# A change to a kernel

A Trainium2 kernel in raw Bass. Each change is traced through the code before it is run; then its result is given, and at the end why.

## The inputs

The reference program's inputs, by name, type and shape:

~~~text
L0_attn_x: float32 [4, 1024, 256]
L0_attn_l_q1: float32 [8]
L0_attn_l_k1: float32 [8]
L0_attn_l_q2: float32 [8]
L0_attn_l_k2: float32 [8]
L0_attn_wq: float32 [512, 256]
L0_attn_wk: float32 [512, 256]
L0_attn_wv: float32 [256, 256]
L0_attn_wo: float32 [256, 256]
L0_ffn_router_weight: float32 [8, 256]
L0_ffn_router_bias: float32 [8]
L0_ffn_gate_up_proj: float32 [8, 256, 512]
L0_ffn_gate_up_proj_bias: float32 [8, 512]
L0_ffn_down_proj: float32 [8, 256, 256]
L0_ffn_down_proj_bias: float32 [8, 256]
~~~

## The kernel

This version passes the check below. Parts that the changes do not touch are left out, as marked.

~~~python
import math
from contextlib import ExitStack
import concourse.bass as bass
from concourse import mybir
F32 = mybir.dt.float32
F32R = mybir.dt.float32r
BF16 = mybir.dt.bfloat16
U32 = mybir.dt.uint32
I32 = mybir.dt.int32
ALU = mybir.AluOpType
ACT = mybir.ActivationFunctionType
AX = mybir.AxisListType
B, S, D = 4, 1024, 256
NH, DH = 8, 32
T = B * S
E, I, LIMIT, ALPHA = 8, 256, 7.0, 1.702
L_INIT = 0.8 - 0.6 * math.exp(-0.3 * 1)
LN_EPS, RMS_EPS = 1e-5, 1e-6
GROUP = DH // NH
P = 128
HC = D // P
CH = 512
CT = CH // P
NCH = T // CH
QT = S // P
MASKED = -1.0e30
QKT = 2 * 2 * NH * DH // P
NIT = B * NH // 2
STEPS = 2 * 2 * QT
NQ = 2 * QT
TOP_K = 2
SLOT_TILES = T * TOP_K // P + E
KB_UNIT = 4
def credited(it, per, event):
    return (it + 1) * per + event + 1
ORDER = [q for pair in zip(range(QT // 2, QT), range(QT // 2)) for q in pair]
USES = 2 * 3 * QT // 2
SLOTS = 3
def query(n):
    return n % NQ // QT, ORDER[n % QT]
def uses(n):
    first = 3 * (n // 2)
    return [(first, [0]), (first + 1, [1])] if n % 2 == 0 else [(first + 2, [0, 1])]
# ... lines 44 to 55 stand in the diff
            return where.enter_context(nc.sbuf_tensor(name, shape, dt))
        def sem(name):
            return ctx.enter_context(nc.semaphore(name))
        q_parts = nc.dram_tensor("q_parts", (NIT, 2, P, S), F32, kind="Internal").ap()
        k_parts = nc.dram_tensor("k_parts", (NIT, 2, P, S), F32, kind="Internal").ap()
# ... lines 61 to 67 stand in the diff
        ident = sb("ident", [P, P])
        identb = sb("identb", [P, P], BF16)
# ... lines 70 to 76 stand in the diff
        lam_s = sb("lam_s", [P, 8])
        neg_lam = lam_s[:, 6:7]
        wo_sb = sb("wo_sb", [P, HC, D])
        gu_sb = sb("gu_sb", [P, HC, E, 2 * I])
        dn_sb = sb("dn_sb", [P, HC, E, D])
        gub_sb = sb("gub_sb", [P, E, 2 * I])
        dnb_sb = sb("dnb_sb", [P, E, D])
        weight = sb("weight", [P, T // P, TOP_K])
        slot_of = sb("slot_of", [P, T // P, TOP_K], U32)
# ... lines 86 to 90 left out
        with ExitStack() as ph:
# ... lines 92 to 95 left out
            before = sb("before", [P, E, E], where=ph)
# ... lines 97 to 110 left out
            XN = [sb(f"XN{h}", [P, CT, D], where=ph) for h in range(2)]
# ... lines 112 to 132 left out
            v_ready = sem("v_ready")
# ... lines 134 to 149 left out
            with nc.Block() as block:
# ... lines 151 to 373 left out
                def _(act):
# ... lines 375 to 377 left out
                    act.sem_inc(v_ready, 8)
                    def deviation(b, h):
                        b, h = b + h // 2, h % 2
                        act.wait_ge(var_ready, credited(b, 2, h))
                        nc.scalar.activation(sd[:], ve[:], ACT.Sqrt).then_inc(std_ready, 1)
                    def turned_rows(b, h):
                        b, h = b + h // 2, h % 2
                        act.wait_ge(v_bank, credited(b, 8, 4 * h + 3 - 8))
                        for c in range(HC):
                            act.wait_ge(xnT_bank, credited(b, 4, 2 * h + c))
                            nc.scalar.copy(XNT[h][:, c, :], tbank[c]).then_inc(xnT_ready, 1)
                    def batch(b, more):
                        for h in range(2):
                            for i in range(QKT):
                                act.wait_ge(qk_bank, credited(b, 2 * QKT, h * QKT + i))
                                act.wait_ge(parts_stored[i % 4], 16 * (4 * b + 2 * h + i // 4 + 1))
                                scale = 1.0 / math.sqrt(DH) if i < QKT // 2 else 1.0
                                nc.scalar.mul(PARTS[i % 4][:, 0, :], qkbank[i % 4], scale).then_inc(hi_ready, 1)
                                if i == 2 and (more or h == 0):
                                    deviation(b, h + 1)
                            if more or h == 0:
# ... lines 399 to 406 stand in the diff
                        batch(b, True)
                    batch(B - 1, False)
# ... lines 409 to 413 left out
                def _(pe):
# ... lines 415 to 422 left out
                    def turn_rows(b, h):
                        b, h = b + h // 2, h % 2
                        pe.wait_ge(xn_ready, credited(b, 2, h))
                        for c in range(HC):
                            pe.wait_ge(xnT_ready, credited(b, 4, 2 * h + c - 2))
                            for i in range(CT):
                                last = nc.tensor.transpose(tbank[c][:, i * P:(i + 1) * P],
                                                           XN[h][:, i, c * P:(c + 1) * P], ident[:])
                            last.then_inc(xnT_bank, 1)
                    def batch(b, more):
                        for h in range(2):
                            pe.wait_ge(xnT_ready, credited(b, 4, 2 * h + 1))
                            for i in range(QKT):
# ... lines 436 to 439 left out
                                last.then_inc(qk_bank, 1)
                            if more or h == 0:
                                turn_rows(b, h + 1)
                            for i in range(CT):
                                pe.wait_ge(logits_ready, credited(b, 8, 4 * h + i - 2))
                                for c in range(HC):
                                    last = nc.tensor.matmul(vbank[i % 2][:, 0:D + E],
                                                            XNT[h][:, c, i * P:(i + 1) * P], wv_sb[:, c, :],
                                                            start=(c == 0), stop=(c == HC - 1))
                                last.then_inc(v_bank, 1)
# ... lines 450 to 454 left out
                    pe.wait_ge(chosen_ready, B)
# ... lines 456 to 459 left out
        with ExitStack() as ph:
            Qs = [sb(f"Qs{u}", [P, 2, S], F32R, where=ph) for u in range(2)]
            Ks = [sb(f"Ks{u}", [P, 2, S], F32R, where=ph) for u in range(2)]
# ... lines 463 to 469 stand in the diff
            row_slot = [sb(f"row_slot{u}", [P, TOP_K], U32, where=ph) for u in range(2)]
            rec = sb("rec", [P, NQ], where=ph)
            coef = sb("coef", [P, NQ], where=ph)
            qk_loaded = [sem(f"qk_loaded{u}") for u in range(2)]
            vj_ready = sem("vj_ready")
            d1_kept = sem("d1_kept")
            rows_loaded = [sem(f"rows_loaded{u}") for u in range(2)]
            row_slot_ready = sem("row_slot_ready")
            scatter_begun = sem("scatter_begun")
            rows_sorted = [sem(f"rows_sorted{u}") for u in range(2)]
            scored = sem("scored")
            maxed = sem("maxed")
            exped = sem("exped")
            rec_done = sem("rec_done")
            coef_done = sem("coef_done")
            combined = sem("combined")
            turned = sem("turned")
# ... lines 487 to 493 stand in the diff
                @block.sync
                def _(sp):
                    def load(it, u):
                        sp.wait_ge(scored, credited(it, USES, (USES // 2) * (u + 1) - 1 - USES))
                        rows = slice(u * 2 * DH, (u + 1) * 2 * DH)
                        for g in range(4):
                            qp = q_parts[it, g % 2, rows, :].rearrange("(m d) t -> d m t", m=2)
                            kp = k_parts[it, g // 2, rows, :].rearrange("(m d) t -> d m t", m=2)
                            sp.dma_start(Qs[u][g * DH:(g + 1) * DH, :, :].bitcast(F32), qp
# ... lines 503 to 516 stand in the diff
                                 gu.rearrange("(c p) e n -> p c (e n)", p=P)).then_inc(ew_loaded, 16)
                    sp.dma_start(dn_sb[:].rearrange("p c e n -> p c (e n)"),
                                 dn.rearrange("(c p) e n -> p c (e n)", p=P)).then_inc(ew_loaded, 16)
                    sp.dma_start(gub_sb[:], gub.partition_broadcast(P)).then_inc(ew_loaded, 16)
                    sp.dma_start(dnb_sb[:], dnb.partition_broadcast(P)).then_inc(ew_loaded, 16)
# ... lines 522 to 564 stand in the diff
                    if k >= len(uses(n)):
                        return
                    use, maps = uses(n)[k]
                    if n % QT == 0 and k == 0:
                        nc.tensor.wait_ge(qk_loaded[head], 16 * 8 * (it + 1))
                    nc.tensor.wait_ge(exped, credited(it, STEPS, last_step(use - SLOTS)))
                    N = (q + 1) * P
                    for m in maps:
                        at = slot[use % SLOTS][:, CH:] if len(maps) > 1 and m else slot[use % SLOTS]
                        for c0 in range(0, N, CH):
                            c1 = min(c0 + CH, N)
                            nc.tensor.matmul(at[:, c0:c1], Qs[head][:, m, q * P:(q + 1) * P],
                                             Ks[head][:, m, c0:c1], start=True, stop=(c1 < N))
                        last = nc.tensor.matmul(at[:, N - P:N], identb[:], maskb[:], start=False, stop=True)
                    last.then_inc(scored, 1)
                def turn(it, n, k):
# ... lines 581 to 594 stand in the diff
                        nc.tensor.wait_ge(vj_ready, credited(it, 2, head))
                    if n % 4 == 0:
# ... lines 597 to 604 stand in the diff
                                ob[DH * g:DH * (g + 1), (n % 4) * P:(n % 4 + 1) * P], Vj[head][:, kb, :],
# ... lines 606 to 632 stand in the diff
                    step = 2 * n + m
                    N = (q + 1) * P
                    use, maps = [x for x in uses(n) if m in x[1]][0]
                    at = slot[use % SLOTS][:, CH:] if len(maps) > 1 and m else slot[use % SLOTS]
# ... lines 637 to 644 stand in the diff
                                         bias=nmax[:, step:step + 1], scale=1.0,
                                         accum_out=dsum[head][:, q, m:m + 1]).then_inc(exped, 1)
                def turn_out(it, n, k):
# ... lines 648 to 689 stand in the diff
                        return
                    use, maps = uses(n)[k]
                    N = (query(n)[1] + 1) * P
                    step = 2 * n + maps[0]
                    src = slot[use % SLOTS][:, 0:N]
                    if len(maps) > 1:
                        src = slot[use % SLOTS][:].rearrange("p (m n) -> p m n", m=2)[:, :, 0:N]
# ... lines 697 to 699 left out
                def inverse(it, n):
                    it, n = it + n // NQ, n % NQ
                    head, q = query(n)
                    nc.vector.wait_ge(exped, credited(it, STEPS, 2 * n + 1))
                    nc.vector.reciprocal(rec[:, n:n + 1], dsum[head][:, q, 1:2]).then_inc(rec_done, 1)
                def ratio(it, n):
                    it, n = it + n // NQ, n % NQ
                    head, q = query(n)
                    nc.vector.wait_ge(rec_done, credited(it, NQ, n))
                    nc.vector.scalar_tensor_tensor(out=coef[:, n:n + 1], in0=dsum[head][:, q, 0:1],
                                                   scalar=neg_lam, in1=rec[:, n:n + 1], op0=ALU.mult,
                                                   op1=ALU.mult).then_inc(coef_done, 1)
                def combine(it, n):
                    it, n = it + n // NQ, n % NQ
                    N = (query(n)[1] + 1) * P
                    nc.vector.wait_ge(coef_done, credited(it, NQ, n))
# ... lines 716 to 746 left out
        with ExitStack() as ph:
# ... lines 748 to 778 left out
            with nc.Block() as block:
# ... lines 780 to 891 left out
                def store(it, n):
                    if not there(it, n):
                        return
                    it, u = it + n // 2, n % 2
                    nc.scalar.wait_ge(y_ready, seen(it, u))
                    nc.scalar.dma_start(ys_v[it, u], ys[u][:]).then_inc(y_stored[u], 16)
# ... lines 898 to 930 left out
                def activate(it, n):
# ... lines 932 to 943 left out
                    nc.vector.scalar_tensor_tensor(out=act_in[u][:], in0=up[u][:], scalar=1.0, in1=glu[u][:],
                                                   op0=ALU.add, op1=ALU.mult).then_inc(act_ready, 1)
                def output(it, n, experts_of):
# ... lines 947 to 952 left out
                    nc.vector.scalar_tensor_tensor(out=ys[u][:], in0=ybank[u][:, 0:D], scalar=0.5,
                                                   in1=dnb_sb[:, bass.ds(e, 1), :].rearrange("p o n -> p (o n)"),
                                                   op0=ALU.mult, op1=ALU.add).then_inc(y_ready, 1)
                @block.vector
                def _(dve):
# ... lines 958 to 962 left out
                    def step(it, n, e):
                        activate(it, n)
                        hidden(it, n + 1, e)
                        output(it, n - 1, e)
# ... lines 967 to 992 stand in the diff
            ms_ready = sem("ms_ready")
            root_ready = sem("root_ready")
            recip_ready = sem("recip_ready")
            on_ready = sem("on_ready")
            on_turned = sem("on_turned")
            onT_ready = sem("onT_ready")
            att_bank = sem("att_bank")
            ff_half = sem("ff_half")
            ff_ready = sem("ff_ready")
            ft_ready = sem("ft_ready")
            silu_ready = sem("silu_ready")
# ... lines 1004 to 1021 stand in the diff
                        sp.wait_ge(res_ready, credited(b, 2, h))
# ... lines 1023 to 1035 stand in the diff
                    for h in range(2):
                        store(B - 1, h)
                    for h in range(2):
                        sp.wait_ge(stored[h], 16 * (B + 1))
                @block.gpsimd
                def _(pool):
                    pool.sem_inc(picked, 4)
                    with pool.Fori(0, B) as b:
                        for h in range(2):
                            pool.wait_ge(ff_ready, credited(b, 2, h - 2))
                            c = b * QT + h * CT
                            nc.gpsimd.tensor_copy(yslot[h][:], slot_of[:, bass.ds(c, CT), :]).then_inc(picked, 1)
                            nc.gpsimd.tensor_copy(yw[h][:], weight[:, bass.ds(c, CT), :]).then_inc(picked, 1)
                            pool.wait_ge(picked, credited(b, 4, 2 * h + 1))
                            pool.sem_inc(gather_begun, 1)
                            for i in range(CT):
                                for k in range(TOP_K):
                                    pool.indirect_dma_start(
# ... lines 1054 to 1059 stand in the diff
                            if more or h == 0:
                                first(b + (h + 1) // 2, (h + 1) % 2)
                            second(b, h)
                    first(0, 0)
                    with eng.Fori(0, B - 1) as b:
                        batch(b, True)
# ... lines 1066 to 1087 stand in the diff
                                    n = t * HC + c
                                    last = nc.tensor.transpose(tbank[k][:, n * P:(n + 1) * P],
                                                               On[:, k * HT + t, c * P:(c + 1) * P], ident[:])
                            last.then_inc(on_turned, 1)
                        pe.wait_ge(gated, credited(b, 2, h - 1))
                        for k in range(2):
                            pe.wait_ge(onT_ready, credited(b, 4, 2 * h + k))
                            for t in range(HT):
                                for c in range(HC):
                                    last = nc.tensor.matmul(wbank[k][:, t * D:(t + 1) * D],
# ... lines 1098 to 1121 stand in the diff
                    def turned_out(b, h):
                        act.wait_ge(att_bank, credited(b, 4, 2 * h - 1))
                        for k in range(2):
                            act.wait_ge(on_turned, credited(b, 4, 2 * h + k))
                            nc.scalar.copy(OnT[:, k * HT:(k + 1) * HT, :, :].rearrange("p t c n -> p (t c n)"),
                                           tbank[k]).then_inc(onT_ready, 1)
# ... lines 1128 to 1141 left out
                def _(dve):
                    for s in (on_ready, d1_step):
                        dve.sem_inc(s, 4)
                    for s in (summed, ms_ready, recip_ready, ff_half, ff_ready, silu_ready, gated, res_ready):
                        dve.sem_inc(s, 2)
                    def normalise(b, h):
# ... lines 1148 to 1166 stand in the diff
                        for i in range(CT):
                            last = nc.vector.tensor_scalar(ff[h][:, i, :], yg[h][:, i, 0, :], yw[h][:, i, 0:1],
                                                           None, ALU.mult)
                        last.then_inc(ff_half, 1)
                        dve.wait_ge(ff_half, credited(b, 2, h))
                        for i in range(CT):
                            last = nc.vector.scalar_tensor_tensor(
                                out=ff[h][:, i, :], in0=yg[h][:, i, 1, :], scalar=yw[h][:, i, 1:2],
                                in1=ff[h][:, i, :], op0=ALU.mult, op1=ALU.add)
                        last.then_inc(ff_ready, 1)
                        dve.wait_ge(root_ready, credited(b, 2, h))
                        nc.vector.reciprocal(root[:], root[:]).then_inc(recip_ready, 1)
# ... lines 1179 to 1192 stand in the diff
                                                       op0=ALU.add, op1=ALU.mult).then_inc(silu_ready, 1)
                        dve.wait_ge(silu_ready, credited(b, 2, h))
                        for k in range(2):
                            dve.wait_ge(att_bank, credited(b, 4, 2 * h + k))
                            part = ft[h][:, k * HT:(k + 1) * HT, :].rearrange("p t d -> p (t d)")
                            last = nc.vector.tensor_tensor(part, part, wbank[k][:], ALU.mult)
                        last.then_inc(gated, 1)
                        dve.wait_ge(gated, credited(b, 2, h))
                        dve.wait_ge(xr_loaded[h], 16 * (b + 1))
                        nc.vector.tensor_tensor(ff[h][:], ft[h][:], xr[h][:], ALU.add).then_inc(res_ready, 1)
# ... lines 1203 to 1232 left out
~~~

## The check

Each version is built for the chip and then run in the instruction-level simulator with its race detector on. The run must end, and the outputs must be finite and agree with the reference within bounds. A version can fail by a data race, a semaphore race, a deadlock, NaN or inf, wrong values, a read of memory that it has not written, or a refusal by the build. The simulator fills memory that was never written with NaN and refuses most reads of bytes that still belong to an earlier tile.

## Change 1, to the kernel above

~~~diff
--- before.py
+++ after.py
@@ -44,12 +44,16 @@
 def last_step(use):
     pair, k = divmod(use, 3)
     return 4 * pair + [0, 1, 3][k]
+def gathers(n):
+    return [(n - 5) // 4] if n % 4 == 1 else []
 def units(n):
-    q = query(n)[1]
-    first = sum(-(-(query(i)[1] + 1) // KB_UNIT) for i in range(n))
-    blocks = list(range(q + 1))
-    return [(first + k, blocks[KB_UNIT * k:KB_UNIT * (k + 1)]) for k in range(-(-(q + 1) // KB_UNIT))]
-UNITS = units(NQ - 1)[-1][0] + 1
+    count = sum(-(-(query(i)[1] + 1) // KB_UNIT) for i in range(n))
+    first = count + sum(len(gathers(i)) for i in range(n))
+    blocks = list(range(query(n)[1] + 1))
+    return [(first + k, count + k, blocks[KB_UNIT * k:KB_UNIT * (k + 1)])
+            for k in range(-(-len(blocks) // KB_UNIT))]
+UNITS = units(NQ - 1)[-1][1] + 1
+FILLS = UNITS + 4
 def build(nc, x, wqk, wv, wo, lam, rw, rb, gu, gub, dn, dnb, out):
     with ExitStack() as ctx:
         def sb(name, shape, dt=F32, where=ctx):
@@ -61,7 +65,6 @@
         xn_dram = nc.dram_tensor("xn_dram", (T, D), F32, kind="Internal").ap()
         xs_dram = nc.dram_tensor("xs_dram", (SLOT_TILES * P, D), F32, kind="Internal").ap()
         ys_dram = nc.dram_tensor("ys_dram", (SLOT_TILES * P, D), F32, kind="Internal").ap()
-        o_dram = nc.dram_tensor("o_dram", (B * NH, P, S), F32, kind="Internal").ap()
         bank = [ctx.enter_context(nc.psum_tensor(f"bank{i}", [P, 2 * CH], F32)) for i in range(3)]
         bank6 = ctx.enter_context(nc.psum_tensor("bank6", [P, CH], F32))
         bank7 = ctx.enter_context(nc.psum_tensor("bank7", [P, CH], F32))
@@ -70,7 +73,7 @@
         maskb = sb("maskb", [P, P], BF16)
         zerob = sb("zerob", [P, CH], BF16)
         gather4 = sb("gather4", [P, DH])
-        V_all = sb("V_all", [P, B * QT, D])
+        VO = sb("VO", [P, NIT, QT, 2 * DH])
         d1_all = sb("d1_all", [P, B * NH, QT])
         lam_in = sb("lam_in", [P, 4, NH])
         lam_w = sb("lam_w", [P, 2, NH])
@@ -399,8 +402,9 @@
                                 turned_rows(b, h + 1)
                             for i in range(CT):
                                 act.wait_ge(v_bank, credited(b, 8, 4 * h + i))
-                                nc.scalar.copy(V_all[:, bass.ds(b * QT + h * CT + i, 1), :],
-                                               vbank[i % 2][:, 0:D].unsqueeze(1)).then_inc(v_ready, 1)
+                                nc.scalar.copy(VO[:, bass.ds(b * (NH // 2), NH // 2), h * CT + i, :],
+                                               vbank[i % 2][:, 0:D].rearrange("p (j d) -> p j d", d=2 * DH)
+                                               ).then_inc(v_ready, 1)
                     deviation(0, 0)
                     turned_rows(0, 0)
                     with act.Fori(0, B - 1) as b:
@@ -463,7 +467,7 @@
             Vj = [sb(f"Vj{u}", [P, QT, DH], where=ph) for u in range(2)]
             Pr = [sb(f"Pr{i}", [P, 2, S], where=ph) for i in range(4)]
             AT = [sb(f"AT{i}", [P, CH], where=ph) for i in range(4)]
-            Ob = [sb(f"Ob{u}", [P, S], where=ph) for u in range(2)]
+            Ob = [sb(f"Ob{i}", [P, CH], where=ph) for i in range(2)]
             dsum = [sb(f"dsum{u}", [P, QT, 2], where=ph) for u in range(2)]
             nmax = sb("nmax", [P, 2 * NQ], where=ph)
             rows = [sb(f"rows{u}", [P, D], where=ph) for u in range(2)]
@@ -487,7 +491,6 @@
             turned_out = sem("turned_out")
             pv_done = sem("pv_done")
             o_out = sem("o_out")
-            o_stored = [sem(f"o_stored{u}") for u in range(2)]
             slot = bank
             tb, ob = bank6, bank7
             with nc.Block() as block:
@@ -503,14 +506,6 @@
                                          ).then_inc(qk_loaded[u], 16)
                             sp.dma_start(Ks[u][g * DH:(g + 1) * DH, :, :].bitcast(F32), kp
                                          ).then_inc(qk_loaded[u], 16)
-                    def store(it, u):
-                        sp.wait_ge(o_out, credited(it, 4, 2 * u + 1))
-                        src = Ob[u][:].rearrange("p (c s n) -> p s c n", s=2, n=P)
-                        dst = o_dram[it * 2 + u].rearrange("p (s c n) -> p s c n", s=2, n=P)
-                        for s in range(2):
-                            sp.dma_start(dst[:, 1 - s], src[:, s]).then_inc(o_stored[u], 16)
-                    for u in range(2):
-                        sp.sem_inc(o_stored[u], 32)
                     for u in range(2):
                         load(0, u)
                     sp.dma_start(gu_sb[:].rearrange("p c e n -> p c (e n)"),
@@ -522,43 +517,37 @@
                     with sp.Fori(0, NIT - 1) as it:
                         for u in range(2):
                             load(it + 1, u)
-                            store(it, u)
-                    for u in range(2):
-                        store(NIT - 1, u)
-                    for u in range(2):
-                        sp.wait_ge(o_stored[u], 32 * (NIT + 1))
                 @block.gpsimd
                 def _(pool):
                     pool.sem_inc(vj_ready, 2)
                     pool.sem_inc(d1_kept, 2)
                     xn_v = xn_dram.rearrange("(t p) d -> t p d", p=P)
-                    with pool.Fori(0, B) as b:
-                        with pool.Fori(0, NH // 2) as jj:
-                            it = b * (NH // 2) + jj
-                            for u in range(2):
-                                pool.wait_ge(pv_done, credited(it, NQ, QT * (u + 1) - 1 - NQ))
-                                nc.gpsimd.tensor_copy(
-                                    Vj[u][:], V_all[:, bass.ds(b * QT, QT), bass.ds(jj * 2 * DH + u * DH, DH)]
-                                ).then_inc(vj_ready, 1)
-                            for u in range(2):
-                                pool.dma_start(rows[u][:], xn_v[it * 2 + u]).then_inc(rows_loaded[u], 16)
-                                nc.gpsimd.tensor_copy(row_slot[u][:].unsqueeze(1),
-                                                      slot_of[:, bass.ds(it * 2 + u, 1), :]
-                                                      ).then_inc(row_slot_ready, 1)
-                            for u in range(2):
-                                pool.wait_ge(rows_loaded[u], 16 * (it + 1))
-                                pool.wait_ge(row_slot_ready, 2 * it + u + 1)
-                                pool.sem_inc(scatter_begun, 1)
-                                for k in range(TOP_K):
-                                    pool.indirect_dma_start(
-                                        xs_dram, bass.IndirectOffsetOnAxis(row_slot[u][:, k:k + 1], 0),
-                                        rows[u][:], None).then_inc(rows_sorted[u], 16)
-                            for u in range(2):
-                                pool.wait_ge(exped, credited(it, STEPS, (STEPS // 2) * (u + 1) - 1))
-                                nc.gpsimd.tensor_copy(d1_all[:, bass.ds(it * 2 + u, 1), :],
-                                                      dsum[u][:, :, 0].unsqueeze(1)).then_inc(d1_kept, 1)
-                            for u in range(2):
-                                pool.wait_ge(rows_sorted[u], 32 * (it + 1))
+                    with pool.Fori(0, NIT) as it:
+                        for u in range(2):
+                            pool.wait_ge(pv_done, credited(it, NQ, QT * (u + 1) - 1 - NQ))
+                            nc.gpsimd.tensor_copy(Vj[u][:].unsqueeze(1), VO[:, bass.ds(it, 1), :, u * DH:(u + 1) * DH]
+                                                  ).then_inc(vj_ready, 1)
+                        for u in range(2):
+                            pool.dma_start(rows[u][:], xn_v[it * 2 + u]).then_inc(rows_loaded[u], 16)
+                            nc.gpsimd.tensor_copy(row_slot[u][:].unsqueeze(1),
+                                                  slot_of[:, bass.ds(it * 2 + u, 1), :]
+                                                  ).then_inc(row_slot_ready, 1)
+                        for u in range(2):
+                            pool.wait_ge(rows_loaded[u], 16 * (it + 1))
+                            pool.wait_ge(row_slot_ready, 2 * it + u + 1)
+                            pool.sem_inc(scatter_begun, 1)
+                            for k in range(TOP_K):
+                                pool.indirect_dma_start(
+                                    xs_dram, bass.IndirectOffsetOnAxis(row_slot[u][:, k:k + 1], 0),
+                                    rows[u][:], None).then_inc(rows_sorted[u], 16)
+                        for u in range(2):
+                            pool.wait_ge(exped, credited(it, STEPS, (STEPS // 2) * (u + 1) - 1))
+                            nc.gpsimd.tensor_copy(d1_all[:, bass.ds(it * 2 + u, 1), :],
+                                                  dsum[u][:, :, 0].unsqueeze(1)).then_inc(d1_kept, 1)
+                        for u in range(2):
+                            pool.wait_ge(rows_sorted[u], 32 * (it + 1))
+                def gathered_place(half, i):
+                    return query(4 * half + i)[1] // (QT // 2) * 2 + i // 2
                 def score(it, n, k):
                     it, n = it + n // NQ, n % NQ
                     head, q = query(n)
@@ -581,14 +570,23 @@
                     un = units(n)
                     if k >= len(un):
                         return
-                    unit, blocks = un[k]
+                    fill, _, blocks = un[k]
                     if k == 0:
                         nc.tensor.wait_ge(combined, credited(it, NQ, n))
-                    nc.tensor.wait_ge(turned_out, credited(it, UNITS, unit - 1))
+                    nc.tensor.wait_ge(turned_out, credited(it, FILLS, fill - 1))
                     for i, kb in enumerate(blocks):
                         last = nc.tensor.transpose(tb[:, i * P:(i + 1) * P],
                                                    Pr[n % 4][:, 0, kb * P:(kb + 1) * P], ident[:])
                     last.then_inc(turned, 1)
+                def gather(it, n):
+                    for half in gathers(n):
+                        nc.tensor.wait_ge(o_out, credited(it, 4, half))
+                        nc.tensor.wait_ge(turned_out, credited(it, FILLS, units(n)[-1][0]))
+                        for i in range(4):
+                            at = gathered_place(half, i) * DH
+                            last = nc.tensor.matmul(tb[:, at:at + DH], Ob[half % 2][:, i * P:(i + 1) * P],
+                                                    gather4[:], start=True, stop=True)
+                        last.then_inc(turned, 1)
                 def values(it, n):
                     head, q = query(n)
                     if n % QT == 0:
@@ -597,8 +595,8 @@
                         nc.tensor.wait_ge(o_out, credited(it, 4, n // 4 - 1))
                         nc.tensor.matmul(ob[:], zerob[:, 0:P], zerob[:], start=True, stop=False,
                                          skip_group_check=True)
-                    for unit, blocks in units(n):
-                        nc.tensor.wait_ge(turned_out, credited(it, UNITS, unit))
+                    for fill, unit, blocks in units(n):
+                        nc.tensor.wait_ge(turned_out, credited(it, FILLS, fill))
                         for i, kb in enumerate(blocks):
                             g = kb % 4
                             last = nc.tensor.matmul(
@@ -606,27 +604,39 @@
                                 AT[unit % 4][:, i * P:(i + 1) * P], start=False, stop=True,
                                 tile_position=(0, DH * g), skip_group_check=True)
                     last.then_inc(pv_done, 1)
-                def pe_tile(it, n, ahead=True):
+                def pe_tile(it, n, ahead=True, start=False):
                     turn(it, n, 0)
                     if ahead:
                         score(it, n + 3, 0)
                     turn(it, n, 1)
                     if ahead:
                         score(it, n + 3, 1)
+                    if start and n == 1:
+                        nc.tensor.sem_inc(turned, 1)
+                    else:
+                        gather(it, n)
                     values(it, n)
                 @block.tensor
                 def _(pe):
                     pe.sem_inc(scored, USES)
-                    pe.sem_inc(turned, UNITS)
+                    pe.sem_inc(turned, FILLS)
                     pe.sem_inc(pv_done, NQ)
                     for n in range(3):
                         for k in range(2):
                             score(0, n, k)
-                    with pe.Fori(0, NIT - 1) as it:
+                    for n in range(NQ):
+                        pe_tile(0, n, start=True)
+                    with pe.Fori(1, NIT - 1) as it:
                         for n in range(NQ):
                             pe_tile(it, n)
                     for n in range(NQ):
                         pe_tile(NIT - 1, n, ahead=(n + 3 < NQ))
+                    nc.tensor.wait_ge(o_out, credited(NIT - 1, 4, 3))
+                    for i in range(4):
+                        at = gathered_place(3, i) * DH
+                        last = nc.tensor.matmul(tb[:, at:at + DH], Ob[1][:, i * P:(i + 1) * P], gather4[:],
+                                                start=True, stop=True)
+                    last.then_inc(turned, 1)
                 def exponential(it, n, m):
                     it, n = it + n // NQ, n % NQ
                     head, q = query(n)
@@ -637,8 +647,8 @@
                     if m == maps[0]:
                         nc.scalar.wait_ge(maxed, credited(it, USES, use))
                     if m == 0:
-                        nc.scalar.wait_ge(turned, credited(it, UNITS, units(n - 4)[-1][0] if n >= 4 else
-                                                           units(NQ + n - 4)[-1][0] - UNITS))
+                        nc.scalar.wait_ge(turned, credited(it, FILLS, units(n - 4)[-1][0] if n >= 4 else
+                                                           units(NQ + n - 4)[-1][0] - FILLS))
                         if n % QT == 0:
                             nc.scalar.wait_ge(d1_kept, credited(it, 2, head - 2))
                     nc.scalar.activation(Pr[n % 4][:, m, 0:N], at[:, 0:N], ACT.Exp,
@@ -648,42 +658,56 @@
                     un = units(n)
                     if k >= len(un):
                         return
-                    unit, blocks = un[k]
-                    nc.scalar.wait_ge(turned, credited(it, UNITS, unit))
+                    fill, unit, blocks = un[k]
+                    nc.scalar.wait_ge(turned, credited(it, FILLS, fill))
                     user = [m for m in range(2 * NQ) if any(
-                        (u + (m // NQ) * UNITS) == unit - 4 + UNITS for u, _ in units(m % NQ))][0]
+                        (u + (m // NQ) * UNITS) == unit - 4 + UNITS for _, u, _ in units(m % NQ))][0]
                     nc.scalar.wait_ge(pv_done, credited(it, NQ, user - NQ))
                     w = len(blocks) * P
                     nc.scalar.copy(AT[unit % 4][:, 0:w], tb[:, 0:w]).then_inc(turned_out, 1)
                 def out_tile(it, n):
-                    head, half = n // QT, n % QT // 4
                     if n % 4 != 3:
                         return
                     nc.scalar.wait_ge(pv_done, credited(it, NQ, n))
-                    if half == 0:
-                        nc.scalar.wait_ge(o_stored[head], 32 * (it + 1))
-                    nc.scalar.copy(Ob[head][:, half * CH:(half + 1) * CH], ob[:]).then_inc(o_out, 1)
-                def act_tile(it, n, ahead=True):
+                    nc.scalar.copy(Ob[n // 4 % 2][:], ob[:]).then_inc(o_out, 1)
+                def gathered_out(it, half, fill):
+                    nc.scalar.wait_ge(turned, credited(it, FILLS, fill))
+                    if half < 0:
+                        it, half = it - 1, half + 4
+                    head, first = half // 2, half % 2 * 2
+                    to = VO[:, bass.ds(it, 1), :, head * DH:(head + 1) * DH].rearrange(
+                        "p o (a t) d -> p (o a) t d", a=2)[:, :, first:first + 2, :]
+                    nc.scalar.copy(to, tb[:, 0:4 * DH].rearrange("p (a t d) -> p a t d", a=2, t=2)
+                                   ).then_inc(turned_out, 1)
+                def act_tile(it, n, ahead=True, start=False):
                     turn_out(it, n, 0)
                     if ahead:
                         exponential(it, n + 2, 0)
                     turn_out(it, n, 1)
                     if ahead:
                         exponential(it, n + 2, 1)
+                    for half in gathers(n):
+                        if start and half < 0:
+                            nc.scalar.sem_inc(turned_out, 1)
+                        else:
+                            gathered_out(it, half, units(n)[-1][0] + 1)
                     out_tile(it, n)
                 @block.scalar
                 def _(act):
                     act.sem_inc(exped, STEPS)
-                    act.sem_inc(turned_out, UNITS)
+                    act.sem_inc(turned_out, FILLS)
                     act.sem_inc(o_out, 4)
                     for n in range(2):
                         for m in range(2):
                             exponential(0, n, m)
-                    with act.Fori(0, NIT - 1) as it:
+                    for n in range(NQ):
+                        act_tile(0, n, start=True)
+                    with act.Fori(1, NIT - 1) as it:
                         for n in range(NQ):
                             act_tile(it, n)
                     for n in range(NQ):
                         act_tile(NIT - 1, n, ahead=(n + 2 < NQ))
+                    gathered_out(NIT - 1, 3, FILLS)
                 def maximum(it, n, k):
                     it, n = it + n // NQ, n % NQ
                     if k >= len(uses(n)):
@@ -967,26 +991,23 @@
                         gate(it, n + 1)
                     run_steps(dve, step, load)
         with ExitStack() as ph:
-            Oq = [sb(f"Oq{h}", [P, NH, CH], where=ph) for h in range(2)]
             xr = [sb(f"xr{h}", [P, CT, D], where=ph) for h in range(2)]
             yg = [sb(f"yg{h}", [P, CT, TOP_K, D], where=ph) for h in range(2)]
             yslot = [sb(f"yslot{h}", [P, CT, TOP_K], U32, where=ph) for h in range(2)]
             yw = [sb(f"yw{h}", [P, CT, TOP_K], where=ph) for h in range(2)]
             d1x = sb("d1x", [P, NH, CT], where=ph)
-            d1e = sb("d1e", [P, CT, NH], where=ph)
-            sq = sb("sq", [P, CT, D], where=ph)
-            square_sum = sb("square_sum", [P, CT, D // GROUP], where=ph)
-            root = sb("root", [P, CT, D // GROUP], where=ph)
+            d1e = sb("d1e", [P, NH // 2, CT, 2], where=ph)
+            sq = sb("sq", [P, NH // 2, CT * 2 * DH], where=ph)
+            square_sum = sb("square_sum", [P, NH // 2, CT * 2 * DH // GROUP], where=ph)
+            root = sb("root", [P, NH // 2, CT * 2 * DH // GROUP], where=ph)
             On = sb("On", [P, CT, D], where=ph)
             OnT = sb("OnT", [P, CT, HC, P], where=ph)
             ff = [sb(f"ff{h}", [P, CT, D], where=ph) for h in range(2)]
             ft = [sb(f"ft{h}", [P, CT, D], where=ph) for h in range(2)]
-            o_loaded = [sem(f"o_loaded{h}") for h in range(2)]
             xr_loaded = [sem(f"xr_loaded{h}") for h in range(2)]
             picked = sem("picked")
             gather_begun = sem("gather_begun")
             y_gathered = [sem(f"y_gathered{h}") for h in range(2)]
-            oc_bank = sem("oc_bank")
             sq_ready = sem("sq_ready")
             d1_step = sem("d1_step")
             summed = sem("summed")
@@ -1004,18 +1025,15 @@
             gated = sem("gated")
             res_ready = sem("res_ready")
             stored = [sem(f"stored{h}") for h in range(2)]
-            obank = [[bank[h][:, 0:CH], bank[h][:, CH:]] for h in range(2)]
             tbank = [bank[2][:, 0:CH], bank[2][:, CH:]]
             wbank = [bank6, bank7]
             HT = CT // 2
+            half_gain = math.sqrt(GROUP) * (1.0 - L_INIT) / 2
             with nc.Block() as block:
                 @block.sync
                 def _(sp):
                     x_v = x.rearrange("(b h t p) d -> b h p t d", b=B, h=2, p=P)
-                    o_v = o_dram.rearrange("(b j) p (h n) -> b h p j n", b=B, h=2)
                     out_v = out.rearrange("(b h t p) d -> b h p t d", b=B, h=2, p=P)
-                    def load_o(b, h):
-                        sp.dma_start(Oq[h][:], o_v[b, h]).then_inc(o_loaded[h], 16)
                     def load_x(b, h):
                         sp.dma_start(xr[h][:], x_v[b, h]).then_inc(xr_loaded[h], 16)
                     def store(b, h):
@@ -1023,13 +1041,8 @@
                         sp.dma_start(out_v[b, h], ff[h][:]).then_inc(stored[h], 16)
                     for h in range(2):
                         sp.sem_inc(stored[h], 16)
-                        load_o(0, h)
-                    for h in range(2):
                         load_x(0, h)
                     with sp.Fori(0, B - 1) as b:
-                        for h in range(2):
-                            sp.wait_ge(oc_bank, credited(b, 4, 2 * h + 1))
-                            load_o(b + 1, h)
                         for h in range(2):
                             store(b, h)
                             load_x(b + 1, h)
@@ -1054,6 +1067,9 @@
                                         yg[h][:, i, k, :], None, ys_dram,
                                         bass.IndirectOffsetOnAxis(yslot[h][:, i, k:k + 1], 0)
                                     ).then_inc(y_gathered[h], 16)
+                def outputs(b, h):
+                    return VO[:, bass.ds(b * (NH // 2), NH // 2), h * CT:(h + 1) * CT, :].rearrange(
+                        "p j t d -> p j (t d)")
                 def run_chunks(eng, first, second):
                     def batch(b, more):
                         for h in range(2):
@@ -1066,22 +1082,11 @@
                     batch(B - 1, False)
                 @block.tensor
                 def _(pe):
-                    for s in (oc_bank, on_turned, att_bank):
+                    for s in (on_turned, att_bank):
                         pe.sem_inc(s, 4)
-                    def assemble(b, h):
-                        pe.wait_ge(o_loaded[h], 16 * (b + 1))
-                        pe.wait_ge(on_ready, credited(b, 4, 2 * h + 1 - 4))
+                    def project(b, h):
+                        pe.wait_ge(on_ready, credited(b, 4, 2 * h + 1))
                         for k in range(2):
-                            for t in range(HT):
-                                for j in range(NH):
-                                    i = k * HT + t
-                                    last = nc.tensor.matmul(
-                                        obank[h][k][:, t * D + j * DH:t * D + (j + 1) * DH],
-                                        Oq[h][:, j, i * P:(i + 1) * P], gather4[:, 0:DH], start=True, stop=True)
-                            last.then_inc(oc_bank, 1)
-                    def project(b, h):
-                        for k in range(2):
-                            pe.wait_ge(on_ready, credited(b, 4, 2 * h + k))
                             pe.wait_ge(onT_ready, credited(b, 4, 2 * h + k - 2))
                             for t in range(HT):
                                 for c in range(HC):
@@ -1098,24 +1103,22 @@
                                                             OnT[:, k * HT + t, c, :], wo_sb[:, c, :],
                                                             start=(c == 0), stop=(c == HC - 1))
                             last.then_inc(att_bank, 1)
-                    run_chunks(pe, assemble, project)
+                    with pe.Fori(0, B) as b:
+                        for h in range(2):
+                            project(b, h)
                 @block.scalar
                 def _(act):
-                    for s in (sq_ready, onT_ready):
-                        act.sem_inc(s, 4)
-                    for s in (root_ready, ft_ready):
+                    act.sem_inc(onT_ready, 4)
+                    for s in (sq_ready, root_ready, ft_ready):
                         act.sem_inc(s, 2)
                     def squares(b, h):
                         act.wait_ge(ms_ready, credited(b, 2, h - 1))
-                        for k in range(2):
-                            act.wait_ge(oc_bank, credited(b, 4, 2 * h + k))
-                            nc.scalar.activation(sq[:, k * HT:(k + 1) * HT, :],
-                                                 obank[h][k].rearrange("p (t d) -> p t d", t=HT), ACT.Square
-                                                 ).then_inc(sq_ready, 1)
+                        nc.scalar.activation(sq[:], outputs(b, h), ACT.Square).then_inc(sq_ready, 1)
                     def curves(b, h):
                         act.wait_ge(on_ready, credited(b, 4, 2 * h - 1))
                         act.wait_ge(ms_ready, credited(b, 2, h))
-                        nc.scalar.activation(root[:], square_sum[:], ACT.Sqrt).then_inc(root_ready, 1)
+                        nc.scalar.activation(root[:], square_sum[:], ACT.Sqrt, scale=1.0 / half_gain ** 2
+                                             ).then_inc(root_ready, 1)
                         act.wait_ge(res_ready, credited(b, 2, h - 2))
                         act.wait_ge(ff_ready, credited(b, 2, h))
                         nc.scalar.activation(ft[h][:], ff[h][:], ACT.Tanh, scale=0.5).then_inc(ft_ready, 1)
@@ -1148,19 +1151,20 @@
                         nc.vector.tensor_copy(d1x[:], d1_all[:, bass.ds(b * NH, NH), h * CT:(h + 1) * CT]
                                               ).then_inc(d1_step, 1)
                         dve.wait_ge(d1_step, credited(b, 4, 2 * h))
-                        nc.vector.scalar_tensor_tensor(out=d1e[:].rearrange("p i j -> p j i"), in0=d1x[:],
-                                                       scalar=GROUP * RMS_EPS, in1=d1x[:], op0=ALU.mult,
-                                                       op1=ALU.mult).then_inc(d1_step, 1)
-                        dve.wait_ge(sq_ready, credited(b, 4, 2 * h + 1))
+                        d1p = d1x[:].rearrange("p (j u) t -> p j u t", u=2)
+                        nc.vector.tensor_tensor(d1e[:].rearrange("p j t u -> p j u t"), d1p, d1p, ALU.mult
+                                                ).then_inc(d1_step, 1)
+                        dve.wait_ge(sq_ready, credited(b, 2, h))
                         dve.wait_ge(root_ready, credited(b, 2, h - 1))
-                        nc.vector.tensor_reduce(square_sum[:], sq[:].rearrange("p t (a c) -> p t a c", c=GROUP), AX.X,
+                        nc.vector.tensor_reduce(square_sum[:], sq[:].rearrange("p j (a c) -> p j a c", c=GROUP), AX.X,
                                                 ALU.add).then_inc(summed, 1)
                         dve.wait_ge(d1_step, credited(b, 4, 2 * h + 1))
                         dve.wait_ge(summed, credited(b, 2, h))
-                        per_head = square_sum[:].rearrange("p t (j a) -> p (t j) a", j=NH)
-                        nc.vector.tensor_tensor(
-                            per_head, per_head, d1e[:].rearrange("p i j -> p (i j)").unsqueeze(2)
-                            .broadcast_to([P, CT * NH, DH // GROUP]), ALU.add).then_inc(ms_ready, 1)
+                        per_head = square_sum[:].rearrange("p j (n a) -> p (j n) a", a=DH // GROUP)
+                        nc.vector.scalar_tensor_tensor(
+                            out=per_head, in0=d1e[:].rearrange("p j t u -> p (j t u)").unsqueeze(2)
+                            .broadcast_to([P, CT * NH, DH // GROUP]), scalar=GROUP * RMS_EPS, in1=per_head,
+                            op0=ALU.mult, op1=ALU.add).then_inc(ms_ready, 1)
                         dve.wait_ge(y_gathered[h], 16 * CT * TOP_K * (b + 1))
                         dve.wait_ge(picked, credited(b, 4, 2 * h + 1))
                         dve.wait_ge(stored[h], 16 * (b + 1))
@@ -1179,14 +1183,15 @@
                         dve.wait_ge(recip_ready, credited(b, 2, h))
                         dve.wait_ge(on_turned, credited(b, 4, 2 * h - 1))
                         for k in range(2):
-                            groups = HT * D // GROUP
-                            nc.vector.scalar_tensor_tensor(
-                                out=On[:, k * HT:(k + 1) * HT, :].rearrange("p t (a c) -> p (t a) c", c=GROUP),
-                                in0=obank[h][k].rearrange("p (a c) -> p a c", c=GROUP),
-                                scalar=math.sqrt(GROUP) / 2 * (1.0 - L_INIT),
-                                in1=root[:, k * HT:(k + 1) * HT, :].rearrange("p t a -> p (t a)").unsqueeze(2)
-                                .broadcast_to([P, groups, GROUP]), op0=ALU.mult, op1=ALU.mult
-                            ).then_inc(on_ready, 1)
+                            for j in range(2 * k, 2 * k + 2):
+                                to = On[:, :, j * 2 * DH:(j + 1) * 2 * DH].rearrange(
+                                    "p t (a c) -> p t a c", c=GROUP)
+                                o4 = VO[:, bass.ds(b * (NH // 2) + j, 1), h * CT:(h + 1) * CT, :].rearrange(
+                                    "p o t (a c) -> p (o t) a c", c=GROUP)
+                                r4 = root[:, j, :].rearrange("p (t a) -> p t a", t=CT).unsqueeze(3).broadcast_to(
+                                    [P, CT, 2 * DH // GROUP, GROUP])
+                                last = nc.vector.tensor_tensor(to, o4, r4, ALU.mult)
+                            last.then_inc(on_ready, 1)
                     def finish(b, h):
                         dve.wait_ge(ft_ready, credited(b, 2, h))
                         nc.vector.scalar_tensor_tensor(out=ft[h][:], in0=ft[h][:], scalar=1.0, in1=ff[h][:],
~~~

### Trace

1. Hunks in order:
- `gathers`, three-field `units`, `FILLS = UNITS + 4`.
- `o_dram` removed.
- `V_all` becomes `VO` [128, 16, 8, 64], the same 32 KiB per partition.
- The phase-1 ScalarE copy writes `VO`.
- `Ob` shrinks to two [128, 512] tiles.
- `o_stored` and the SP `store` go, with their waits.
- The Pool loop is flattened and `Vj` is read from `VO`; `gathered_place` is added.
- `turn` counts fills; the new `gather` writes `tb` (bank6) from `Ob`.
- `values` counts fills.
- PE: trip 0 peeled with `nc.tensor.sem_inc(turned, 1)`, plus a final gather.
- `exponential` and `turn_out` count fills.
- ScalarE: new `gathered_out` into `VO`, and a peeled trip with `nc.scalar.sem_inc(turned_out, 1)`.
- Last phase: `Oq`, `obank`, `o_loaded`, `oc_bank` and `assemble` go; `sq`, `square_sum`, `root`, `d1e` are reshaped; the gain moves into the Sqrt scale; `On` is built from `VO`.

2. Fill numbers. `ORDER` = [4,0,5,1,6,2,7,3], so units per n are 2,1,2,1,…; `UNITS` = 24 and `FILLS` = 28. Gathers fall at n = 1, 5, 9, 13 with halves −1, 0, 1, 2. The fills are: n0: 0,1; n1: 2; gather 3; n2: 4,5; n3: 6; n4: 7,8; n5: 9; gather 10; n6: 11,12; n7: 13; n8: 14,15; n9: 16; gather 17; n10: 18,19; n11: 20; n12: 21,22; n13: 23; gather 24; n14: 25,26; n15: 27. That makes 28, and both engines issue them in this order.

3. Steady-state gather, it = 5, n = 1. The `o_out` wait is `credited(5, 4, -1)` = 24: the credit of 4 plus all 20 copies of trips 0 to 4. `Ob[-1 % 2]` is `Ob[1]`, which `out_tile` wrote at n = 15 (`15 // 4 % 2` = 1). The `turned_out` wait on fill 2 frees `tb`. `gathered_out` waits on `turned` fill 3, and `turn` for fill 4 waits on `turned_out` fill 3. The chain is closed.

4. Does `out_tile` overwrite `Ob` too early now that `o_stored` is gone? `Ob[0]` is rewritten at n = 11 and read by the gather at n = 5. ScalarE passes the `turned` wait for fill 10, attached to the last of those matmuls, before it reaches n = 11. `Ob[1]`, written at n = 7, follows the wait on fill 3; the write at n = 15 follows fill 17.

5. Placement. For half 1, q = 6,2,7,3 gives places 2,0,3,1. `tb` read as (a t d) holds q 2,3 and then 6,7. The destination `(a t)` with `first` = 2 selects tiles 2,3,6,7, which matches. Half 0 has q = 4,0,5,1, the same places, and destination 0,1,4,5. The four matmuls each use `start=True` on disjoint 32-column ranges. The Trainium skill, "PSUM — Partial Sum Buffer", states that such a start clears bits and not data, and nothing accumulates here.

6. `VO` reuse. Phase 1 writes `VO[4b..4b+3, h*4+i, :]` for all b, h, i, so every byte is written before Pool reads it. Can `gathered_out` overwrite a head's V before Pool has copied it? The chain runs from the copy through `vj_ready`, `values` at n = 0 or 8, `pv_done`, `out_tile`, `o_out` and the gather to `turned`. Halves 0 and 1 follow the head-0 copy; halves 2 and 3 follow the head-1 copy.

7. Last trip. The final PE gather has no `turned_out` wait of its own, but `values(15, 15)` just before it waits on fill 27. ScalarE waits for `credited(15, 28, 28)` = 477, and `turned` totals 28 + 16·28 + 1 = 477. No hang arises there.

8. Peeled trip on PE, it = 0, n = 1. The stream is `turn(0,1,0)`, whose last transpose increments `turned` from 30 to 31, then `score(0,4,0)`, `score(0,4,1)`, then `nc.tensor.sem_inc(turned, 1)`. ScalarE's `turn_out(0,1,0)` waits for `credited(0, 28, 2)` = 31 and then reads `tb`. Is the bare increment ordered after the transpose's increment?
- The score waits are on `exped` steps `last_step(3)` = 4 and `last_step(4)` = 5.
- These are `exponential(0,2,·)`, issued in `act_tile(0,0)`, before ScalarE waits for 31.
- They therefore say nothing about the completion of fill 2.

The Trainium skill, "PSUM — Partial Sum Buffer", states that semaphore operations run on the sequencer, which waits only for earlier instructions to be dispatched and not to complete. Two unordered increments can thus bring `turned` to 31. If the bare one lands first, ScalarE reads bank6 while the transpose still writes it.

9. Peeled trip on ScalarE, n = 1. The copy for fill 2 increments `turned_out` from 30 to 31. `exponential(0,3,0)` and `exponential(0,3,1)` follow, then `nc.scalar.sem_inc(turned_out, 1)`.
- The waits in between are `maxed` use 5 and `turned` at `units(15)[-1][0] - FILLS` = −1, value 28, which the credit already meets.
- Use 5 is scored in `pe_tile(0,0)`, before the transpose of fill 2, so neither wait covers the copy's completion.

PE's `values(0,1)` waits for `turned_out` ≥ 31 before reading `AT[2]`, and either increment can meet it. This is a second ambiguous wait. The opening `sem_inc` credits differ, because they precede every engine increment on their semaphores.

10. Last phase, shapes.
- `outputs` merges t (step 64) with d (64) into [128, 4, 256], which matches `sq`.
- The reduce over groups of 4 gives [128, 4, 64].
- `per_head` has (j n) = 32 rows of 8, with n = (t u), which matches `d1e` flattened as (j t u).
- `d1x` rows are head 2j+u, as `d1_all` is indexed by `it * 2 + u`.
- All these operands are fp32 SBUF with at most three free dims.

11. Values. The reciprocal of sqrt(ss / `half_gain`²) is `half_gain` / sqrt(ss), the old scalar times the old reciprocal. The epsilon term is still `GROUP * RMS_EPS`·d1².

12. Last phase, waits.
- `sq_ready` now has credit 2 and one increment per chunk, waited at `credited(b, 2, h)`.
- `On` is now split by columns, and `project` waits for both halves at `2 * h + 1`.
- The overwrite of `On` is held by `on_turned` at `2 * h - 1`.
- `root` is rewritten only after `on_ready` at `2 * h - 1`.
- The removed `assemble` waits guarded only `Oq` and `obank`.
- The ScalarE driver lines 1128 to 1141 are left out.

13. Weighing. Counts, placement, shapes and values agree, and no cycle appears. The fault lies in steps 8 and 9: a bare `sem_inc` issued mid-stream on a semaphore whose previous engine increment is still outstanding. The ambiguity stands in the program on every schedule and is met in trip 0 at n = 1, first at ScalarE's wait `turned` ≥ 31. The race on bank6 is only a possible consequence of it. The forecast is a semaphore race.

Verdict before the run: it fails with a semaphore race (chance of passing: 23 in 100).

### Result

The version failed with a semaphore race.

~~~text
SemaphoreRace: Activation (I-2942) waits for semaphore $150 turned >= 31, which can be met by PE (I-1747) (incremented it to 31) and also by PE (I-1756) (incremented it to 32): on hardware the wait may pass after either.
~~~

## Trying a fix

Step 8 found it: PE (I-1747) is the transpose of fill 2 and PE (I-1756) the bare `sem_inc(turned, 1)`, unordered at `turned >= 31`. Step 9 names the same slip on `turned_out`. Each bare increment needs a wait for fill 2's own increment first.

~~~diff
--- before.py
+++ after.py
@@ -613,4 +613,5 @@
                         score(it, n + 3, 1)
                     if start and n == 1:
+                        nc.tensor.wait_ge(turned, credited(it, FILLS, units(n)[-1][0]))
                         nc.tensor.sem_inc(turned, 1)
                     else:
@@ -689,4 +690,5 @@
                     for half in gathers(n):
                         if start and half < 0:
+                            nc.scalar.wait_ge(turned_out, credited(it, FILLS, units(n)[-1][0]))
                             nc.scalar.sem_inc(turned_out, 1)
                         else:
~~~

Both new waits ask for 31, which each engine's own fill 2 instruction supplies, so neither can wait on the increment behind it. The bare increments then take the counts from 31 to 32, ordered after everything that the waits for 31 count. Totals are unchanged and `turn` for fill 4 still gets its 32. The remaining risk is a second fault, in `VO` reuse or the last phase, that the first message hid; the traced waits and shapes make that unlikely. Chance of passing: 86 in 100.

The patched version passed the check.

The run confirms that both guards together satisfy the check; neither hunk ran alone, and the patched version was not run on a chip. The patch cures the fault and keeps the whole change. In the patched version the added waits hold back only the bare increments: PE's next wait, in `values(0, 1)`, and ScalarE's next, for `turned` ≥ 33, already imply the added ones. "Needs" is too strong: the waits that `gather` and `gathered_out` carry would also order the bare increments.

## Why change 1 failed

The rule that decides the case: an increment that a wait for at least a count did not count is safe if it is ordered after the wait, or after the increments that the wait counted. At `turn_out(0, 1, 0)` the bare one was ordered after neither. Before the change only engine transposes raised `turned` after the credit, and only copies raised `turned_out`. A chip could be harmed, by a read of bank6 during the transpose (not run).

The trace in hindsight. Step 8 decided it. The fills recount to 28, the last wait to 477, and `last_step(3)` and `last_step(4)` to 4 and 5. The second fault, the unguarded `nc.scalar.sem_inc(turned_out, 1)` of step 9, was never reported by a run: the patched version keeps that line and guards it, and a version with only the first hunk is not run. The patched version differs from the failing one only in the two waits, which supports steps 3 to 7 and 10 to 12 in the simulator. Step 12 rested in part on the left-out ScalarE driver, and step 9 on the left-out placing of `maximum`.

To carry over. When a bare `sem_inc` mid-stream keeps a count in step, check it against each wait for at least a count on that semaphore that does not count it: it is safe if it is ordered after the wait, or after the increments that the wait counts. Where it replaces an engine instruction, the waits of that instruction may give this order, and so does a wait for the previous increment itself. With no such order it can land before the previous engine increment on that semaphore and meet that increment's waiter early.
